# A change to a kernel

A Trainium2 kernel in raw Bass. Each change is traced through the code before it is run; then its result is given, and at the end why.

## The inputs

From the reference program:

~~~python
kernel_name = 'mk_hybrid_d1_jaxref_r8_39ab5f'
~~~

The reference program's inputs, by name, type and shape:

~~~text
L0_attn_a_content: float32 [4, 1024, 128]
L0_attn_a_Wq: float32 [128, 128]
L0_attn_a_Wk: float32 [128, 128]
L0_attn_a_Wv: float32 [128, 128]
L0_attn_b_w_qkv: float32 [384, 128]
L0_attn_b_w_out: float32 [128, 128]
L0_attn_b_b_out: float32 [128]
L0_ffn_router_w: float32 [128, 8]
L0_ffn_expert_bias: float32 [8]
L0_ffn_w1: float32 [8, 128, 128]
L0_ffn_w2: float32 [8, 128, 128]
L0_ffn_w3: float32 [8, 128, 128]
L0_ffn_sw1: float32 [128, 128]
L0_ffn_sw2: float32 [128, 128]
L0_ffn_sw3: float32 [128, 128]
~~~

## The kernel

This version passes the check below. Parts that the changes do not touch are left out, as marked.

~~~python
from contextlib import ExitStack
import numpy as np
import concourse.bass as bass
from concourse import mybir
F32 = mybir.dt.float32
BF16 = mybir.dt.bfloat16
F32R = mybir.dt.float32r
ALU = mybir.AluOpType
ACT = mybir.ActivationFunctionType
AX = mybir.AxisListType
P = 128
B = 4
S = 1024
D = 128
HD = 8
NG = 4
GH = 4
GR = GH * HD
NT = S // P
TILES = B * NT
CHUNK = 512
CT = CHUNK // P
CHUNKS = B * S // CHUNK
HALVES = S // CHUNK
E = 8
NE = E + 1
PRODUCTS = 3
ROWS = PRODUCTS * HD
MAXROW = ROWS
TILE_ROWS = 32
LIMBS = 2
SLOTS = 4
HEADS = NG * GH
EPS = 1e-5
SCALE = float(HD) ** -0.5
DMA = 16
GROUPS = B * NG
SPANS = GROUPS * HALVES
UNITS = CT * HALVES * 2
TOTAL = 2 * SPANS * UNITS
EXP_HEADS = (2, 3, 0, 1)
FFN_UNITS = HALVES * NE
LAYER_UNITS = B * FFN_UNITS
PROB_SLOTS = 4
BANKS = 7
WEIGH_LAG = 2
FILL_AT = 3
LEAD = 30
TURN_AT = 2
X_SLOTS = 3
H3_AT = 3
PACE, LATE_PACE, LATE_FROM = 7, 5, 800
CHAIN = 19
LOADS = 2 * GH
STORES = 3
SCALAR, VECTOR = "read by ScalarE", "read by VectorE"
READER = {"turn": SCALAR, "q": SCALAR, "k": SCALAR, "v": SCALAR, "logits": SCALAR, "h1": SCALAR, "y": SCALAR,
          "exp": SCALAR, "oturn": SCALAR, "omix": SCALAR, "maxima": SCALAR, "sums": SCALAR,
          "qk": VECTOR, "scores": VECTOR, "h3": VECTOR, "mix": VECTOR}
class Buffers:
    pass
def heads_of(unit):
    pair = unit % 2
    return 2 * pair, 2 * pair + 1
def place(p):
    layer, of_layer = divmod(p, SPANS)
    b, of_batch = divmod(of_layer, NG * HALVES)
    half, g = divmod(of_batch, NG)
    return layer * GROUPS + b * NG + g, half
def span_of(n, half):
    layer, b, g = group_of(n)
    return layer * SPANS + (b * HALVES + half) * NG + g
def group_of(n):
    return n // GROUPS, n % GROUPS // NG, n % NG
def masked_after(n):
    return n < GROUPS
def pieces_of(n, j, half, part):
    lo, hi, edge = half * CHUNK, (half + 1) * CHUNK, (j + 1) * P
    if not masked_after(n) or edge <= lo:
        pieces = [("all", lo, hi)]
    elif edge > hi:
        pieces = [("ones", lo, hi)]
    else:
        pieces = [("ones", lo, edge), ("all", edge, hi), ("diagonal", j * P, edge)]
    first = lo + part * (CHUNK // 2)
    cut = [(kind, max(q0, first), min(q1, first + CHUNK // 2)) for kind, q0, q1 in pieces]
    return [piece for piece in cut if piece[1] < piece[2]]
def diagonal(blk):
    n, half = place(blk // NT)
    return masked_after(n) and blk % NT // CT == half
def staged(at, *stages):
    out = {}
    for later, item in stages:
        out.setdefault(at + later, []).append(item)
    return out
def add_side(side, more):
    for at, items in more.items():
        side.setdefault(at, []).extend(items)
def projected_a(c, at):
    return staged(at, (0, ("stats", 0, c)), (1, ("moments", 0, c)), (3, ("apply", 0, c)), (6, ("turn", 0, c)),
                  (7, ("q", 0, c)), (9, ("k", 0, c)), (9, ("low", 0, c)), (9, ("store", 0, c)), (11, ("v", 0, c)))
def projected_b(c, at):
    return staged(at, (0, ("stats", 2, c)), (1, ("moments", 2, c)), (3, ("apply", 2, c)), (8, ("turn", 2, c)),
                  *((10 + 2 * use + i, ("qk", 2, c, use, i)) for use in range(2) for i in range(2)),
                  (14, ("v", 2, c)), (14, ("rotate", 2, c)),
                  (19, ("high", 2, c)), (19, ("low", 2, c)), (19, ("store", 2, c)))
def prepared(layer, c, at):
    return staged(at, (0, ("stats", layer, c)), (1, ("moments", layer, c)), (3, ("apply", layer, c)),
                  (8, ("turn", layer, c)), (11, ("logits", layer, c)))
def chained(layer, c, width, at):
    return staged(at, *((k, ("chain", layer, c, width, k)) for k in range(CHAIN)))
def mixed_heads(c, at):
    return staged(at, (0, ("oturn", c)), (3, ("omix", c)), (5, ("oadd", c)))
def feed_forward(k, at):
    return staged(at, (0, ("h1", k)), (H3_AT, ("h3", k)), (H3_AT + 1, ("product", k)), (H3_AT + 1, ("hidden", k)),
                  (7, ("y", k)), (9, ("gate", k)))
def routed(layer, c, width, at):
    side = {}
    for h in range(width):
        add_side(side, prepared(layer, c + h, at + 3 * h))
    at += 3 * width + 10
    add_side(side, chained(layer, c, width, at))
    return side, at + 10
def woven():
    side = {110: [("bweights",)]}
    for c in range(CT, CHUNKS):
        add_side(side, projected_a(c, 6 + 16 * (c - CT)))
    ready, of_chunk = [], NG * UNITS
    for b in range(B):
        more, at = routed(1, b * HALVES, HALVES, (b + 1) * HALVES * of_chunk + 13)
        add_side(side, more)
        ready += [at] * HALVES
    for c in range(CHUNKS - 1):
        at = (CHUNKS + c + 1) * of_chunk + 12
        add_side(side, mixed_heads(c, at))
        width = HALVES if c < CHUNKS // 2 else 1
        if (c + 1) % width == 0:
            more, at = routed(3, c + 1 - width, width, at + 8 - 3 * (width - 1))
            add_side(side, more)
            ready += [at] * width
    free = 0
    for chunk, at in enumerate(ready):
        for e in range(NE):
            free = max(free, at)
            if free + 9 >= TOTAL:
                break
            add_side(side, feed_forward(chunk * NE + e, free))
            free += PACE if free < LATE_FROM else LATE_PACE
        if chunk < CHUNKS:
            add_side(side, projected_b(chunk, free + 14))
    for p in range(2 * SPANS - 1):
        add_side(side, staged((p + 1) * UNITS + 2 * WEIGH_LAG + 3, (0, ("sums", p)), (2, ("finish", p))))
    return side
def scores_of(unit):
    items = [("scores", unit, i) for i in range(2)]
    if unit % UNITS == UNITS - 1:
        items.append(("combine", unit // UNITS))
    return items
def attention(side):
    items = []
    for p in range(2 * SPANS):
        add_side(side, {(p + 1) * UNITS + TURN_AT + 1 - LEAD: [("maxima", p)]})
    for step in range(TOTAL):
        blk, part = divmod(step, 2)
        if step % UNITS == 0 and step:
            n, half = place(step // UNITS - 1)
            if half == HALVES - 1 and n + SLOTS < 2 * GROUPS:
                items.append(("load", n + SLOTS))
        items += side.get(step, [])
        for k in range(2):
            items.append(("exp", blk, part * 2 + k))
            whole = blk + 1 - WEIGH_LAG
            if part and not k and whole > 0 and whole % NT == 0:
                items.append(("copy", whole // NT - 1))
        if step + LEAD < TOTAL:
            items += scores_of(step + LEAD)
        if part and diagonal(blk):
            items.append(("mask", blk))
        if blk >= WEIGH_LAG:
            items.append(("weigh", blk - WEIGH_LAG, part))
            if part and blk < NG * HALVES * NT and blk % NT == FILL_AT:
                items.append(("fill", blk - WEIGH_LAG))
        else:
            items.append(("warm", blk, part))
    return items
def begun():
    plan = []
    for first in range(0, CT, 2):
        pair = range(first, first + 2)
        plan += [(kind, 0, c) for c in pair for kind in ("stats", "moments")]
        plan += [("apply", 0, c) for c in pair]
        plan += [(kind, 0, c) for c in pair for kind in ("turn", "q", "k", "low", "store")]
        plan += [("v", 0, c) for c in pair]
        plan += [("load", 0)] if not first else [("wsplit",), ("load", 1)]
    side = {6: [("load", 2)], 16: [("load", 3)], UNITS + TURN_AT + 1: [("maxima", 0)]}
    for unit in range(LEAD):
        plan += side.get(unit, []) + scores_of(unit)
    return plan
def ended(done):
    last, p, c = 2 * SPANS * NT, 2 * SPANS - 1, CHUNKS - 1
    items = [("weigh", blk, part) for blk in range(last - WEIGH_LAG, last) for part in range(2)]
    items += [("copy", p), ("sums", p), ("finish", p)]
    units = list(range(done, 2 * LAYER_UNITS))
    late = len(units) - NE
    assert late > 2
    stages = [[("oturn", c)], [("omix", c), ("oadd", c)], [("stats", 3, c), ("moments", 3, c), ("apply", 3, c)],
              [("turn", 3, c)], [("logits", 3, c)], [("chain", 3, c, 1, k) for k in range(CHAIN)]]
    side = {}
    for i, stage in enumerate(stages):
        add_side(side, {1 + i * (late - 1) // len(stages): stage})
    items += [("h1", done), ("h3", done), ("product", done)]
    for i, k in enumerate(units):
        items += side.get(i, [])
        if i + 1 < len(units):
            items += [("h1", k + 1), ("h3", k + 1), ("product", k + 1)]
        items.append(("mix", k))
        if k % NE == NE - 1:
            items.append(("out", k % LAYER_UNITS // NE))
    return items
def make_plan():
    side = woven()
    items = begun() + attention(side)
    units = [item[1] for item in items if item[0] == "h1"]
    for k in range(LAYER_UNITS + NE - 1, len(units), NE):
        items.insert(items.index(("gate", k)) + 1, ("out", k % LAYER_UNITS // NE))
    return items + ended(len(units))
class Counts:
    def __init__(self, plan):
        self.uses = {SCALAR: {}, VECTOR: {}}
        self.ring, self.order = {}, []
        self.kind = {}
        for item in plan:
            if item[0] in READER:
                self.ring[item] = len(self.order)
                self.order.append(item)
                uses = self.uses[READER[item[0]]]
                uses[item] = len(uses)
            of_kind = self.kind.setdefault(item[0], {})
            of_kind[item] = len(of_kind)
        self.turns, self.scaled, self.chains, chained = {}, {}, {}, 0
        for item in plan:
            if item[0] in ("turn", "oturn"):
                self.turns[item] = len(self.turns)
            if item[0] in ("y", "omix"):
                self.scaled[item] = len(self.scaled)
            if item[0] == "chain":
                _, layer, c, width, k = item
                assert chained % CHAIN == k
                for h in range(width):
                    self.chains[(layer, c + h)] = chained // CHAIN
                chained += 1
        self.read = {SCALAR: {}, VECTOR: {}}
        for item in plan:
            held = ("h3", *item[1:]) if item[0] == "product" else item
            if held[0] in READER and item[0] != "h3":
                read = self.read[READER[held[0]]]
                read[held] = len(read)
        added = [("y" if item[0] == "gate" else "omix", *item[1:]) for item in plan if item[0] in ("gate", "oadd")]
        assert added == list(self.scaled)
        self.loads_of_slot = {}
        for item in plan:
            if item[0] == "load":
                slot = item[1] % SLOTS
                self.loads_of_slot[item[1]] = sum(1 for k in self.loads_of_slot if k % SLOTS == slot) + 1
    def use(self, *item):
        return self.uses[READER[item[0]]][item]
    def freed(self, *item):
        return self.read[READER[item[0]]][item]
    def bank(self, *item):
        return self.ring[item] % BANKS
    def held_by(self, *item):
        i = self.ring[item] - BANKS
        return self.order[i] if i >= 0 else None
    def added_before(self, item, plan):
        return sum(1 for other in plan[:plan.index(item)] if other[0] in ("gate", "oadd"))
    def nth(self, *item):
        return self.kind[item[0]][item]
    def readers_of_turn(self, t):
        item = next(item for item, k in self.turns.items() if k == t)
        if item[0] == "oturn":
            return [("omix", item[1])]
        _, layer, c = item
        if layer % 2:
            return [("logits", layer, c)]
        return [("qk", layer, c, 1, 1) if layer else ("k", layer, c), ("v", layer, c)]
def allocate(nc, ctx):
    m = Buffers()
    def sb(name, shape, dt=F32):
        return ctx.enter_context(nc.sbuf_tensor(name, shape, dt))
    m.x = sb("x", [P, TILES * D])
    m.attn = sb("attn", [P, 2, CT * D])
    m.rope = sb("rope", [P, 2, S])
    m.ident = sb("ident", [P, P])
    m.zeros = sb("zeros", [P, P])
    m.w_q = sb("w_q", [P, 2, 2, D])
    m.w_v = sb("w_v", [P, D])
    m.w_out = sb("w_out", [P, D])
    m.b_out = sb("b_out", [P, D])
    m.w_router = sb("w_router", [P, E])
    m.e_bias = sb("e_bias", [P, E])
    m.w2 = sb("w2", [P, NE, D])
    m.w_hi, m.w_lo = (sb(name, [P, 2, NE, D], F32R) for name in ("w_hi", "w_lo"))
    m.gates = sb("gates", [P, TILES, NE])
    m.stats = sb("stats", [P, 2, CT, 6])
    m.mv = sb("mv", [P, 2, CT, 2])
    m.shifted = sb("shifted", [P, 2, CT])
    m.lower = sb("lower", [P, 2, CT])
    m.rstd = sb("rstd", [P, TILES])
    m.expo = sb("expo", [P, CT])
    m.xn = sb("xn", [P, 2, CHUNK])
    m.xt = sb("xt", [P, 2, CHUNK])
    m.x_hi, m.x_lo = (sb(name, [P, X_SLOTS, CHUNK], F32R) for name in ("x_hi", "x_lo"))
    m.limbs = sb("limbs", [P, LIMBS, 2 * CHUNK], F32R)
    m.prod_c = sb("prod_c", [P, 2 * CHUNK])
    m.prod_s = sb("prod_s", [P, 2 * CHUNK])
    m.qx = sb("qx", [P, SLOTS, S], F32R)
    m.kx = sb("kx", [P, SLOTS, S], F32R)
    m.vg = sb("vg", [P, TILES, HEADS, HD + 1])
# ... lines 319 to 327 left out
    m.pdiag = sb("pdiag", [P, 2, GH, P])
    m.sums = sb("sums", [P, S])
    m.recip = sb("recip", [P, NT, GH, 1])
    m.heads = sb("heads", [P, NT, GH, HD])
    m.silu = sb("silu", [P, 2, CHUNK])
    m.first = sb("first", [P, 2, CHUNK])
    m.hid = sb("hid", [P, 2, CHUNK])
    m.scaled = sb("scaled", [P, 2, CHUNK])
    m.logits = sb("logits", [P, 2, NT, E])
    m.room = sb("room", [P, 6, NT, E])
    m.rank = sb("rank", [P, NT, E])
    m.small = sb("small", [P, 4, NT])
    ps_banks = ctx.enter_context(nc.psum_tensor("ps_banks", [P, BANKS, CHUNK], F32))
    ps_sum = ctx.enter_context(nc.psum_tensor("ps_sum", [P, CHUNK], F32))
    m.banks = tuple(ps_banks[:, i, :] for i in range(BANKS))
    m.acc = ps_sum[:, :]
    m.qk_rows = nc.dram_tensor("qk_rows", (B, 2, PRODUCTS, P, S), F32R, kind="Internal").ap()
    return m
def signals(nc, ctx):
    s = Buffers()
    def sem(name):
        return ctx.enter_context(nc.semaphore(name))
# ... lines 350 to 353 left out
    s.cleared, s.constants, s.w_high, s.w_split = (sem(k) for k in ("cleared", "constants", "w_high", "w_split"))
    s.moments, s.stats_done, s.shifted, s.rstd_done, s.xn_done = (
        sem(k) for k in ("moments", "stats_done", "shifted", "rstd_done", "xn_done"))
    s.filled = {SCALAR: sem("filled_scalar"), VECTOR: sem("filled_vector")}
    s.freed = {SCALAR: sem("freed_scalar"), VECTOR: sem("freed_vector")}
    s.x_low, s.product, s.rotated, s.high, s.low = (sem(k) for k in ("x_low", "product", "rotated", "high", "low"))
    s.stored = [sem(f"stored{h}") for h in range(HALVES)]
    s.group_loaded = [sem(f"group_loaded{slot}") for slot in range(SLOTS)]
# ... lines 362 to 364 left out
    s.inverted, s.finished, s.headed = (sem(k) for k in ("inverted", "finished", "headed"))
    s.hidden, s.added, s.mixed = (sem(k) for k in ("hidden", "added", "mixed"))
    s.weighted = sem("weighted")
    s.biased = sem("biased")
    s.step, s.exped, s.gated = (sem(k) for k in ("step", "exped", "gated"))
    s.put = sem("put")
    return s
def tile_cols(tile):
    return slice(tile * D, (tile + 1) * D)
def chunk_cols(c):
    return slice(c * CHUNK, (c + 1) * CHUNK)
def limb_slot(m, layer, c):
    if layer == 0 and c % 2:
        return tuple(buf[:, :].bitcast(F32R) for buf in (m.prod_c, m.prod_s))
    return m.limbs[:, 0, :], m.limbs[:, 1, :]
def whole_qk(m, c):
    return (m.hid if c % 2 else m.silu)[:, :, :].rearrange("p i n -> p (i n)")
def x_slot(counts, layer, c):
    return counts.nth("logits", layer, c) % X_SLOTS
def ffn_unit(k):
    c, e = divmod(k % LAYER_UNITS, NE)
    return 1 + k // LAYER_UNITS * 2, c, e
def sync_program(sp, m, s, a, out, plan, counts):
    def first_loads():
        def x_load(b):
            sp.dma_start(m.x[:, b * NT * D:(b + 1) * NT * D].rearrange("p (t d) -> p t d", d=D),
                         a["x"][b, :, :].rearrange("(t p) d -> p t d", p=P)).then_inc(s.x_loaded[b], DMA)
        for h in range(HALVES):
# ... lines 393 to 407 left out
    def b_weights():
        last = ("k", 0, CHUNKS - 1), ("v", 0, CHUNKS - 1)
        for item in last:
            sp.wait_ge(s.filled[READER[item[0]]], counts.use(*item) + 1)
        for dst, src in ((m.w_q[:, 0, 0, :], a["b_wq"]), (m.w_q[:, 1, 0, :], a["b_wk"]),
                         (m.w_q[:, 0, 1, :], a["b_wq_swapped"]), (m.w_q[:, 1, 1, :], a["b_wk_swapped"]),
                         (m.w_v[:, :], a["b_wv"]), (m.rope[:, :, :], a["rope"])):
            sp.dma_start(dst, src).then_inc(s.b_weights, DMA)
    def store(layer, c):
        b, h = divmod(c, HALVES)
        n = counts.nth("store", layer, c)
        rows = m.qk_rows[b].rearrange("c r p s -> (c r) p s")[:, :, h * CHUNK:(h + 1) * CHUNK].bitcast(F32)
        high, low = (limb.bitcast(F32).rearrange("p (c s) -> p c s", c=2) for limb in limb_slot(m, layer, c))
        sp.wait_ge(s.high, n + 1)
        for r in (slice(0, 4, 3), slice(1, 6, 4)):
            sp.dma_start(rows[r].rearrange("k p s -> p k s"), high).then_inc(s.stored[h], DMA)
        sp.wait_ge(s.low, n + 1)
        sp.dma_start(rows[2:5:2].rearrange("k p s -> p k s"), low).then_inc(s.stored[h], DMA)
    def load(n):
        layer, b, g = group_of(n)
        for h in range(HALVES):
            sp.wait_ge(s.stored[h], DMA * STORES * (counts.nth("store", layer * 2, b * HALVES + h) // HALVES + 1))
        if n >= SLOTS:
            last = ("exp", (span_of(n - SLOTS, HALVES - 1) + 1) * NT - 1, GH - 1)
            sp.wait_ge(s.filled[SCALAR], counts.use(*last) + 1)
        for i, dst in enumerate((m.qx, m.kx)):
            for h in range(GH):
                sp.dma_start(dst[TILE_ROWS * h:TILE_ROWS * h + ROWS, n % SLOTS, :].bitcast(F32),
                             m.qk_rows[b, i, :, g * GR + h:(g + 1) * GR:GH, :].rearrange("c r s -> r c s").bitcast(F32)
                             ).then_inc(s.group_loaded[n % SLOTS], DMA)
    def load_maxima(p):
        n, half = place(p)
        for limb in range(LIMBS):
            sp.wait_ge(s.split, LIMBS * p + limb + 1)
            for h in range(GH):
                row = TILE_ROWS * h + MAXROW + limb
                sp.dma_start(m.qx[row:row + 1, n % SLOTS, half * CHUNK:(half + 1) * CHUNK].bitcast(F32).rearrange(
                    "p (t q) -> p t q", q=P), m.mlimbs[h * CT:(h + 1) * CT, limb, :].bitcast(F32)
                    ).then_inc(s.max_loaded, DMA)
    def store_out(c):
        b, h = divmod(c, HALVES)
        k = LAYER_UNITS + (c + 1) * NE - 1
        if ("mix", k) in counts.kind["mix"]:
            sp.wait_ge(s.mixed, counts.nth("mix", k) + 1)
        else:
            sp.wait_ge(s.added, counts.scaled[("y", k)] + 1)
        rows = out[b, h * CHUNK:(h + 1) * CHUNK, :].rearrange("(t p) d -> p t d", p=P)
        sp.dma_start(rows, m.x[:, chunk_cols(c)].rearrange("p (t d) -> p t d", d=D)).then_inc(s.put, DMA)
    first_loads()
    for kind, *of in plan:
        if kind == "store":
            store(*of)
        elif kind == "load":
            load(*of)
        elif kind == "maxima":
            load_maxima(*of)
        elif kind == "bweights":
# ... lines 465 to 472 left out
def pool_program(pool, m, s, plan, counts):
    def clear():
# ... lines 475 to 479 left out
        pool.wait_ge(s.cleared, 3)
        pool.affine_select(out=m.ident[:, :], in_=m.ident[:, :], compare_op=ALU.not_equal, fill=1.0,
                           base=0, pattern=[[-1, P]], channel_multiplier=1)
        pool.affine_select(out=m.causal[:, :], in_=m.causal[:, :], compare_op=ALU.is_ge, fill=0.0,
                           base=0, pattern=[[1, P]], channel_multiplier=-1)
        pool.memset(m.w01[:, HD:HD + 1], 1.0)
# ... lines 486 to 490 left out
    def split_weights():
        pool.wait_ge(s.raw_weights, DMA * 4)
        pool.tensor_scalar(m.raw_w13[:, 1, :, :], m.raw_w13[:, 1, :, :], 0.5, 0.0, ALU.mult, ALU.add
                           ).then_inc(s.w_high, 1)
        for n in range(2):
            pool.wait_ge(s.w_high, n + 1)
            pool.tensor_scalar(m.w_hi[:, n, :, :], m.raw_w13[:, n, :, :], 1.0, 0.0, ALU.mult, ALU.add
                               ).then_inc(s.w_high, 1)
            pool.wait_ge(s.w_high, n + 2)
            pool.tensor_tensor(m.w_lo[:, n, :, :], m.raw_w13[:, n, :, :], m.w_hi[:, n, :, :].bitcast(F32),
                               ALU.subtract).then_inc(s.w_split, 1)
    def deviations(layer, c):
        i = counts.nth("stats", layer, c)
        pool.wait_ge(s.stats_done, (i + 1) * CT)
        if i >= 2:
            pool.wait_ge(s.rstd_done, i - 1)
        pool.tensor_scalar(m.shifted[:, i % 2, :], m.mv[:, i % 2, :, 1], EPS, 0.0, ALU.add, ALU.add
                           ).then_inc(s.shifted, 1)
        pool.tensor_scalar(m.lower[:, i % 2, :], m.mv[:, i % 2, :, 0], -1.0, 0.0, ALU.mult, ALU.add
                           ).then_inc(s.shifted, 1)
        pool.wait_ge(s.shifted, 2 * (i + 1))
        pool.tensor_tensor(m.rstd[:, c * CT:(c + 1) * CT], m.shifted[:, i % 2, :], m.expo[:, :], ALU.pow
                           ).then_inc(s.rstd_done, 1)
    def apply(layer, c):
        n, i = counts.nth("apply", layer, c), counts.nth("stats", layer, c)
        pool.wait_ge(s.rstd_done, i + 1)
        if n >= 2:
            turned = [item for item in counts.turns if item[0] == "turn"][n - 2]
            pool.wait_ge(s.filled[SCALAR], counts.use(*turned) + 1)
        for t in range(CT):
            tile = c * CT + t
            last = pool.tensor_scalar(m.xn[:, n % 2, t * P:(t + 1) * P], m.x[:, tile_cols(tile)],
                                      m.lower[:, i % 2, t:t + 1], m.rstd[:, tile:tile + 1], ALU.add, ALU.mult)
        last.then_inc(s.xn_done, 1)
    def low_of_x(layer, c):
        slot = x_slot(counts, layer, c)
        t = counts.turns[("turn", layer, c)]
        pool.wait_ge(s.freed[SCALAR], counts.freed("turn", layer, c) + 1)
        pool.tensor_tensor(m.x_lo[:, slot, :], m.xt[:, t % 2, :], m.x_hi[:, slot, :].bitcast(F32),
                           ALU.subtract).then_inc(s.x_low, 1)
    def rotate(layer, c):
        pool.wait_ge(s.product, c + 1)
        pool.tensor_tensor(m.prod_c[:, :], m.prod_c[:, :], m.prod_s[:, :], ALU.add).then_inc(s.rotated, 1)
    def low_limb(layer, c):
        n = counts.nth("store", layer, c)
        high, low = limb_slot(m, layer, c)
        pool.wait_ge(s.high, n + 1)
        if layer == 0:
            pool.wait_ge(s.freed[SCALAR], counts.freed("k", layer, c) + 1)
        source = m.prod_c[:, :] if layer else whole_qk(m, c)
        pool.tensor_tensor(low, source, high.bitcast(F32), ALU.subtract).then_inc(s.low, 1)
    def split_max(p):
        pool.wait_ge(s.freed[SCALAR], counts.freed("maxima", p) + 1)
        if p:
            pool.wait_ge(s.max_loaded, DMA * LIMBS * GH * p)
        pool.tensor_scalar(m.mlimbs[:, 0, :], m.turned_max[:, :], 1.0, 0.0, ALU.mult, ALU.add).then_inc(s.split, 1)
        pool.wait_ge(s.split, LIMBS * p + 1)
        pool.tensor_tensor(m.mlimbs[:, 1, :], m.turned_max[:, :], m.mlimbs[:, 0, :].bitcast(F32), ALU.subtract
                           ).then_inc(s.split, 1)
    def mask(blk):
        d = counts.nth("mask", blk)
        pool.wait_ge(s.freed[SCALAR], counts.freed("exp", blk, GH - 1) + 1)
        if d >= 2:
            earlier = [item for item in counts.kind["mask"]][d - 2][1]
            pool.wait_ge(s.weighed, earlier + 1)
        at = blk % CT * P
        pool.tensor_tensor(m.pdiag[:, d % 2, :, :], m.probs[:, blk % PROB_SLOTS, :, at:at + P],
                           m.causal[:, :].unsqueeze(1).to_broadcast([P, GH, P]), ALU.mult).then_inc(s.masked, 1)
    def finish(p):
        n, half = place(p)
        _, b, g = group_of(n)
        c, turn = b * HALVES + half, slice(p % 2 * CT, (p % 2 + 1) * CT)
        src = m.sums[:, p % 2 * CHUNK:(p % 2 + 1) * CHUNK].rearrange("p (t h r) -> p t h r", t=CT, h=GH)
        if masked_after(n):
            dst = m.heads[:, turn, :, :]
        else:
            if c >= 2:
                pool.wait_ge(s.filled[SCALAR], counts.use("oturn", c - 2) + 1)
            dst = m.attn[:, c % 2, :].rearrange("p (t n h d) -> p t n h d", t=CT, n=NG, h=GH)[:, :, g, :, :]
        pool.wait_ge(s.inverted, p + 1)
        pool.tensor_tensor(dst, src[:, :, :, 0:HD], m.recip[:, turn, :, :].to_broadcast([P, CT, GH, HD]), ALU.mult
                           ).then_inc(s.finished, 1)
        if masked_after(n):
# ... lines 574 to 576 left out
    def first_into_hidden(k):
        pool.wait_ge(s.freed[VECTOR], counts.freed("h3", k) + 1)
        pool.wait_ge(s.freed[SCALAR], counts.freed("h1", k) + 1)
        pool.tensor_tensor(m.hid[:, k % 2, :], m.hid[:, k % 2, :], m.first[:, k % 2, :], ALU.mult
                           ).then_inc(s.hidden, 1)
    def add_gated(k):
        layer, c, e = ffn_unit(k)
# ... lines 584 to 587 left out
        for t in range(CT):
            part = m.scaled[:, i % 2, t * D:(t + 1) * D]
            last = pool.tensor_scalar(part, part, m.gates[:, c * CT + t, e:e + 1], 0.0, ALU.mult, ALU.add)
        last.then_inc(s.weighted, 1)
        x = m.x[:, chunk_cols(c)]
        pool.wait_ge(s.weighted, k + 1)
        pool.tensor_tensor(x, x, m.scaled[:, i % 2, :], ALU.add).then_inc(s.added, 1)
    def add_scaled(item, c):
        i = counts.scaled[item]
        x = m.x[:, chunk_cols(c)]
        pool.wait_ge(s.freed[SCALAR], counts.freed(*item) + 1)
        if i:
            pool.wait_ge(s.added, i)
        pool.tensor_tensor(x, x, m.scaled[:, i % 2, :], ALU.add).then_inc(s.added, 1)
    def add_bias(c):
        x = m.x[:, chunk_cols(c)].rearrange("p (t d) -> p t d", d=D)
        pool.wait_ge(s.added, counts.scaled[("y", (c + 1) * NE - 1)] + 1)
        pool.wait_ge(s.other_weights, DMA * 6)
        pool.wait_ge(s.xn_done, counts.nth("apply", 2, c) + 1)
        pool.wait_ge(s.stats_done, (counts.nth("stats", 2, c) + 1) * CT)
        pool.tensor_tensor(x, x, m.b_out[:, :].unsqueeze(1).to_broadcast([P, CT, D]), ALU.add).then_inc(s.biased, 1)
    clear()
    for kind, *of in plan:
        if kind == "wsplit":
            split_weights()
        elif kind == "moments":
            deviations(*of)
        elif kind == "v" and of[0] == 2:
            add_bias(of[1])
        elif kind == "logits":
            low_of_x(*of)
        elif kind == "rotate":
            rotate(*of)
        elif kind == "low":
            low_limb(*of)
        elif kind == "maxima":
            split_max(*of)
        elif kind == "mask":
            mask(*of)
        elif kind == "apply":
            apply(*of)
        elif kind == "finish":
            finish(*of)
        elif kind == "hidden":
            first_into_hidden(*of)
        elif kind == "gate":
            add_gated(*of)
        elif kind == "oadd":
            pool.wait_ge(s.biased, of[0] + 1)
            add_scaled(("omix", *of), of[0])
def scalar_program(act, m, s, plan, counts):
    def take(item):
        act.wait_ge(s.filled[SCALAR], counts.use(*item) + 1)
        return m.banks[counts.bank(*item)]
    def turn(item):
        bank = take(item)
        t = counts.turns[item]
        if t >= 2:
            for reader in counts.readers_of_turn(t - 2):
                act.wait_ge(s.filled[READER[reader[0]]], counts.use(*reader) + 1)
            done = [k for k in counts.turns if k[0] == "turn" and k[1] % 2 and counts.turns[k] <= t - 2]
            if done:
                act.wait_ge(s.x_low, len(done))
        if item[0] == "oturn" or item[1] % 2 == 0:
            act.activation(m.xt[:, t % 2, :], bank, ACT.Copy).then_inc(s.freed[SCALAR], 1)
            return
        layer, c = item[1:]
        act.activation(m.xt[:, t % 2, :], bank, ACT.Copy)
        before = (counts.nth("logits", layer, c) - X_SLOTS + 1) * NE - 1
        if before >= 0:
            act.wait_ge(s.filled[VECTOR], counts.use("h3", before) + 1)
        act.activation(m.x_hi[:, x_slot(counts, layer, c), :], bank, ACT.Copy).then_inc(s.freed[SCALAR], 1)
    def high_limb(c):
        n = counts.nth("store", 2, c)
        act.wait_ge(s.stored[(n - 1) % HALVES], DMA * STORES * ((n - 1) // HALVES + 1))
        act.wait_ge(s.rotated, c + 1)
        act.activation(m.limbs[:, 0, :], m.prod_c[:, :], ACT.Copy).then_inc(s.high, 1)
    def split_qk(i, c):
        bank = take(("qk"[i], 0, c))
        cols = slice(i * CHUNK, (i + 1) * CHUNK)
        if i == 0 and c >= 2:
            act.wait_ge(s.stored[c % HALVES], DMA * STORES * (c // HALVES))
            act.wait_ge(s.low, c - 1)
        high = act.activation(limb_slot(m, 0, c)[0][:, cols], bank, ACT.Copy)
        if i:
            high.then_inc(s.high, 1)
        act.activation(whole_qk(m, c)[:, cols], bank, ACT.Copy).then_inc(s.freed[SCALAR], 1)
    def values(layer, c):
        bank = take(("v", layer, c)).rearrange("p (t n d h) -> p t n h d", t=CT, n=NG, h=GH)
        act.wait_ge(s.constants, 1)
        if layer == 2:
            act.wait_ge(s.weighed, (c // HALVES + 1) * HALVES * NG * NT)
        for n in range(NG):
            last = act.activation(m.vg[:, c * CT:(c + 1) * CT, n * GH:(n + 1) * GH, 0:HD], bank[:, :, n, :, :], ACT.Copy)
        last.then_inc(s.freed[SCALAR], 1)
    def exponent(blk, k):
        bank = take(("exp", blk, k))
        if k == 0:
            if blk >= PROB_SLOTS:
                act.wait_ge(s.weighed, blk - PROB_SLOTS + 1)
            elif blk >= 2:
                act.wait_ge(s.w_split, 2)
        act.activation(m.probs[:, blk % PROB_SLOTS, EXP_HEADS[k], :], bank, ACT.Exp, scale=SCALE
                       ).then_inc(s.freed[SCALAR], 1)
    def copy_sums(p):
        act.wait_ge(s.weighed, NT * (p + 1))
        if p >= 2:
            act.wait_ge(s.finished, p - 1)
        act.activation(m.sums[:, p % 2 * CHUNK:(p % 2 + 1) * CHUNK], m.acc, ACT.Copy).then_inc(s.acc_copied, 1)
    def keep_turned_sums(p):
        bank = take(("sums", p))
        act.activation(m.sums[:, p % 2 * CHUNK:(p % 2 + 1) * CHUNK], bank, ACT.Copy).then_inc(s.freed[SCALAR], 1)
    def keep_turned_max(p):
        bank = take(("maxima", p))
        if p:
            act.wait_ge(s.split, LIMBS * p)
        act.activation(m.turned_max[:, :], bank[0:GH * CT, 0:P], ACT.Copy).then_inc(s.freed[SCALAR], 1)
    def keep_logits(layer, c):
        bank = take(("logits", layer, c))
        b, h = divmod(c, HALVES)
        same = [i for of, i in counts.chains.items() if of[1] % (2 * HALVES) == c % (2 * HALVES)
                and i < counts.chains[(layer, c)]]
        if same:
            act.wait_ge(s.gated, same[-1] + 1)
        act.activation(m.logits[:, b % 2, h * CT:(h + 1) * CT, :].rearrange("p t e -> p (t e)"), bank[:, 0:CT * E],
                       ACT.Copy).then_inc(s.freed[SCALAR], 1)
    def chain_exp(layer, c, width):
        i = counts.chains[(layer, c)]
        act.wait_ge(s.step, CHAIN * i + 2)
        act.activation(m.room[:, 0, 0:width * CT, :], m.room[:, 0, 0:width * CT, :], ACT.Exp).then_inc(s.exped, 1)
    def keep_first(k):
        bank = take(("h1", k))
        if k >= 2:
            act.wait_ge(s.freed[VECTOR], counts.freed("h3", k - 2) + 1)
        if ("hidden", k) in counts.kind["hidden"]:
            act.activation(m.silu[:, k % 2, :], bank, ACT.Tanh, scale=0.5)
            if k >= 2:
                act.wait_ge(s.hidden, k - 1)
            act.activation(m.first[:, k % 2, :], bank, ACT.Copy).then_inc(s.freed[SCALAR], 1)
        else:
            act.activation(m.silu[:, k % 2, :], bank, ACT.Silu).then_inc(s.freed[SCALAR], 1)
    def mixed(item):
        bank = take(item)
        i = counts.scaled[item]
        if i >= 2:
            act.wait_ge(s.added, i - 1)
        act.activation(m.scaled[:, i % 2, :], bank, ACT.Copy).then_inc(s.freed[SCALAR], 1)
    for item in plan:
        kind, *of = item
        if kind in ("turn", "oturn"):
            turn(item)
        elif kind == "high":
            high_limb(of[1])
        elif kind in ("q", "k"):
            split_qk("qk".index(kind), of[1])
        elif kind == "v":
            values(*of)
        elif kind == "exp":
            exponent(*of)
        elif kind == "copy":
            copy_sums(*of)
        elif kind == "logits":
            keep_logits(*of)
        elif kind == "sums":
            keep_turned_sums(*of)
        elif kind == "maxima":
            keep_turned_max(*of)
        elif kind == "chain" and of[3] == 1:
            chain_exp(*of[:3])
        elif kind == "h1":
            keep_first(*of)
        elif kind in ("y", "omix"):
            mixed(item)
def vector_program(dve, m, s, plan, counts):
    def take(item):
        dve.wait_ge(s.filled[VECTOR], counts.use(*item) + 1)
        return m.banks[counts.bank(*item)]
    def statistics(layer, c):
        i = counts.nth("stats", layer, c)
        b = c // HALVES
        if layer == 0:
            dve.wait_ge(s.x_loaded[b] if b else s.x_first[c], DMA)
        elif layer == 1:
            dve.wait_ge(s.headed, (c + 1) * NG)
        elif layer == 2:
            dve.wait_ge(s.added, counts.scaled[("y", (c + 1) * NE - 1)] + 1)
        else:
            dve.wait_ge(s.added, counts.scaled[("omix", c)] + 1)
        if i >= 2:
            dve.wait_ge(s.rstd_done, i - 1)
        for t in range(CT):
            dve.bn_stats(m.stats[:, i % 2, t, :], m.x[:, tile_cols(c * CT + t)]).then_inc(s.moments, 1)
    def moments(layer, c):
        i = counts.nth("stats", layer, c)
        dve.wait_ge(s.moments, (i + 1) * CT)
        for t in range(CT):
            dve.bn_aggr(m.mv[:, i % 2, t, :], m.stats[:, i % 2, t, :]).then_inc(s.stats_done, 1)
    def rope_product(layer, c, use, i):
        bank = take(("qk", layer, c, use, i))
        dve.wait_ge(s.b_weights, DMA * 6)
        n = counts.nth("store", layer, c)
        if use == 0 and i == 0:
            dve.wait_ge(s.low, n)
            if c == 0:
# ... lines 792 to 797 left out
        dve.tensor_tensor(dst, bank, m.rope[:, use, h * CHUNK:(h + 1) * CHUNK], ALU.mult
                          ).then_inc(s.freed[VECTOR], 1)
        if use and i:
            dve.wait_ge(s.freed[VECTOR], counts.freed("qk", layer, c, use, i) + 1)
            dve.sem_inc(s.product, 1)
    def take_max(unit, k):
        bank = take(("scores", unit, k))
        i, half = divmod(unit % UNITS // 2, HALVES)
        col = heads_of(unit)[k] * CT + i
        dve.tensor_reduce(m.negmax[:, unit // UNITS % 2, half, col:col + 1], bank, AX.X, ALU.max, negate=True
                          ).then_inc(s.freed[VECTOR], 1)
    def combine(p):
        dve.wait_ge(s.freed[VECTOR], counts.freed("scores", (p + 1) * UNITS - 1, 1) + 1)
        if p:
            dve.wait_ge(s.filled[SCALAR], counts.use("maxima", p - 1) + 1)
        dve.tensor_tensor(m.lowest[:, :], m.negmax[:, p % 2, 0, :], m.negmax[:, p % 2, 1, :], ALU.min
                          ).then_inc(s.combined, 1)
    def invert(p):
        turn = slice(p % 2 * CT, (p % 2 + 1) * CT)
        dve.wait_ge(s.freed[SCALAR], counts.freed("sums", p) + 1)
        if p >= 2:
            dve.wait_ge(s.finished, p - 1)
        src = m.sums[:, p % 2 * CHUNK:(p % 2 + 1) * CHUNK].rearrange("p (t h r) -> p t h r", t=CT, h=GH)
        dve.reciprocal(m.recip[:, turn, :, :], src[:, :, :, HD:HD + 1]).then_inc(s.inverted, 1)
    def gated_hidden(k):
        bank = take(("h3", k))
        if k >= 2:
            tail = ("mix", k - 2) in counts.kind["mix"]
            done = ("mix", k - 2) if tail else ("y", k - 2)
            dve.wait_ge(s.filled[READER[done[0]]], counts.use(*done) + 1)
        dve.wait_ge(s.freed[SCALAR], counts.freed("h1", k) + 1)
        if ("hidden", k) in counts.kind["hidden"]:
            dve.scalar_tensor_tensor(m.hid[:, k % 2, :], m.silu[:, k % 2, :], 1.0, bank, ALU.add, ALU.mult
                                     ).then_inc(s.freed[VECTOR], 1)
        else:
            dve.scalar_tensor_tensor(m.hid[:, k % 2, :], m.silu[:, k % 2, :], 2.0, bank, ALU.mult, ALU.mult
                                     ).then_inc(s.freed[VECTOR], 1)
    def add_mixed(k):
        bank = take(("mix", k))
        layer, c, e = ffn_unit(k)
        dve.wait_ge(s.gated, counts.chains[(layer, c)] + 1)
        dve.wait_ge(s.constants, 1)
        dve.wait_ge(s.added, counts.added_before(("mix", k), plan))
        i = counts.nth("mix", k)
        if i:
# ... lines 843 to 850 left out
        dve.sem_inc(s.freed[VECTOR], 1)
    def chain(layer, c, width, k):
        i = counts.chains[(layer, c)]
        tiles = width * CT
        logits = m.logits[:, c // HALVES % 2, c % HALVES * CT:c % HALVES * CT + tiles, :]
        prob, sel, eq, hot, sel2, hot2 = (m.room[:, n, 0:tiles, :] for n in range(6))
        small, rank = m.small[:, :, 0:tiles], m.rank[:, 0:tiles, :]
        def wide(n):
            return small[:, n, :].unsqueeze(2).to_broadcast([P, tiles, E])
# ... lines 860 to 867 left out
        if CHAIN * i + k:
            dve.wait_ge(s.step, CHAIN * i + k)
        src, out = (sel, hot) if k < 12 else (sel2, hot2)
        if k == 0:
# ... lines 872 to 883 left out
        elif k in (6, 12):
            done = dve.tensor_reduce(small[:, 2, :], src, AX.X, ALU.max)
        elif k in (7, 13):
            done = dve.tensor_tensor(eq, src, wide(2), ALU.is_equal)
        elif k in (8, 14):
            done = dve.tensor_tensor(eq, eq, rank, ALU.mult)
        elif k in (9, 15):
            done = dve.tensor_reduce(small[:, 3, :], eq, AX.X, ALU.max)
        elif k in (10, 16):
# ... lines 893 to 897 left out
        else:
            done = dve.tensor_tensor(m.gates[:, c * CT:c * CT + tiles, 0:E], hot, prob, ALU.mult)
        done.then_inc(s.step, 1)
        if k == CHAIN - 1:
            dve.wait_ge(s.step, CHAIN * (i + 1))
            dve.sem_inc(s.gated, 1)
    dve.memset(m.acc, 0.0).then_inc(s.acc_cleared, 1)
    for item in plan:
# ... lines 906 to 924 left out
def tensor_program(pe, m, s, plan, counts):
    def bank_of(item):
        holder = counts.held_by(*item)
        if holder:
            pe.wait_ge(s.freed[READER[holder[0]]], counts.freed(*holder) + 1)
        return m.banks[counts.bank(*item)]
    def turn(layer, c):
        i = counts.nth("apply", layer, c)
        pe.wait_ge(s.xn_done, i + 1)
        bank = bank_of(("turn", layer, c))
        for t in range(CT):
            last = pe.transpose(bank[:, t * P:(t + 1) * P], m.xn[:, i % 2, t * P:(t + 1) * P], m.ident[:, :])
        last.then_inc(s.filled[SCALAR], 1)
    def turn_heads(c):
        pe.wait_ge(s.finished, SPANS + (c + 1) * NG)
        bank = bank_of(("oturn", c))
        for t in range(CT):
            last = pe.transpose(bank[:, t * P:(t + 1) * P], m.attn[:, c % 2, t * D:(t + 1) * D], m.ident[:, :])
        last.then_inc(s.filled[SCALAR], 1)
    def queries_keys(layer, c, use, i):
        t = counts.turns[("turn", layer, c)]
        pe.wait_ge(s.freed[SCALAR], counts.freed("turn", layer, c) + 1)
        pe.wait_ge(s.b_weights, DMA * 6)
        pe.matmul(bank_of(("qk", layer, c, use, i)), m.w_q[:, i, use, :], m.xt[:, t % 2, :], start=True, stop=True
                  ).then_inc(s.filled[VECTOR], 1)
    def query_or_key(i, c):
        t = counts.turns[("turn", 0, c)]
        pe.wait_ge(s.freed[SCALAR], counts.freed("turn", 0, c) + 1)
        pe.wait_ge(s.a_weights, DMA * 3)
        pe.matmul(bank_of(("qk"[i], 0, c)), m.w_q[:, i, 0, :], m.xt[:, t % 2, :], start=True, stop=True
                  ).then_inc(s.filled[SCALAR], 1)
    def values(layer, c):
        t = counts.turns[("turn", layer, c)]
        bank = bank_of(("v", layer, c))
        for k in range(CT):
            last = pe.matmul(bank[:, k * D:(k + 1) * D], m.xt[:, t % 2, k * P:(k + 1) * P], m.w_v[:, :],
                             start=True, stop=True, skip_group_check=True)
        last.then_inc(s.filled[SCALAR], 1)
    def scores(unit, k):
        p = unit // UNITS
        n, qhalf = place(p)
# ... lines 966 to 973 left out
        pe.matmul(bank_of(("scores", unit, k)), m.qx[rows, n % SLOTS, tile * P:(tile + 1) * P],
                  m.kx[rows, n % SLOTS, half * CHUNK:(half + 1) * CHUNK], start=True, stop=True
                  ).then_inc(s.filled[VECTOR], 1)
    def turn_max(p):
        pe.wait_ge(s.combined, p + 1)
        bank = bank_of(("maxima", p))
        pe.transpose(bank[0:GH * CT, 0:P], m.lowest[:, :], m.ident[:, :]).then_inc(s.filled[SCALAR], 1)
    def turn_sums(p):
        pe.wait_ge(s.acc_copied, p + 1)
        bank = bank_of(("sums", p))
        for t in range(CT):
            at = p % 2 * CT + t
            last = pe.transpose(bank[:, t * P:(t + 1) * P], m.sums[:, at * P:(at + 1) * P], m.ident[:, :])
        last.then_inc(s.filled[SCALAR], 1)
    def exponent(blk, k):
        p, j = divmod(blk, NT)
        n, half = place(p)
        h = EXP_HEADS[k]
        rows = slice(TILE_ROWS * h, TILE_ROWS * h + MAXROW + LIMBS)
        if j == 0 and k == 0:
            pe.wait_ge(s.max_loaded, DMA * LIMBS * GH * (p + 1))
        bank = bank_of(("exp", blk, k))
        pe.matmul(bank, m.kx[rows, n % SLOTS, j * P:(j + 1) * P],
                  m.qx[rows, n % SLOTS, half * CHUNK:(half + 1) * CHUNK], start=True, stop=True
                  ).then_inc(s.filled[SCALAR], 1)
    def warm(blk, part):
        pe.wait_ge(s.acc_cleared, 1)
        for t in range(2):
            pe.matmul(m.acc[:, t * P:(t + 1) * P], m.zeros[:, :], m.ident[:, :], start=True, stop=True,
                      skip_group_check=True)
    def fill():
        for t in range(CT):
            pe.matmul(m.acc[:, t * P:(t + 1) * P], m.zeros[:, :], m.ident[:, :], start=False, stop=False,
                      skip_group_check=True)
    def weigh(blk, part):
        p, j = divmod(blk, NT)
        n, half = place(p)
        _, b, g = group_of(n)
        if part == 0:
            pe.wait_ge(s.freed[SCALAR], counts.freed("exp", blk, GH - 1) + 1)
            if j == 0 and blk:
                pe.wait_ge(s.acc_copied, p)
# ... lines 1016 to 1029 left out
    def router(layer, c):
        t = counts.turns[("turn", layer, c)]
        pe.wait_ge(s.freed[SCALAR], counts.freed("turn", layer, c) + 1)
        pe.wait_ge(s.other_weights, DMA * 6)
        bank = bank_of(("logits", layer, c))
        for k in range(CT):
            last = pe.matmul(bank[:, k * E:(k + 1) * E], m.xt[:, t % 2, k * P:(k + 1) * P], m.w_router[:, :],
                             start=True, stop=True, skip_group_check=True)
        last.then_inc(s.filled[SCALAR], 1)
    def hidden(k, w, dst):
        layer, c, e = ffn_unit(k)
        slot = x_slot(counts, layer, c)
        x_hi, x_lo = m.x_hi[:, slot, :], m.x_lo[:, slot, :]
        for i, (weights, x) in enumerate(((m.w_hi, x_hi), (m.w_hi, x_lo), (m.w_lo, x_hi))):
            last = pe.matmul(dst, weights[:, w, e, :], x, start=i == 0, stop=i == 2)
        return last
    def first_hidden(k):
        layer, c, e = ffn_unit(k)
        pe.wait_ge(s.x_low, counts.nth("logits", layer, c) + 1)
        pe.wait_ge(s.w_split, 2)
        hidden(k, 0, bank_of(("h1", k))).then_inc(s.filled[SCALAR], 1)
    def second_hidden(k):
        hidden(k, 1, bank_of(("h3", k))).then_inc(s.filled[VECTOR], 1)
    def mix_experts(kind, k):
        e = k % NE
        if ("hidden", k) in counts.kind["hidden"]:
            pe.wait_ge(s.hidden, k + 1)
        else:
            pe.wait_ge(s.freed[VECTOR], counts.freed("h3", k) + 1)
        pe.wait_ge(s.other_weights, DMA * 6)
        bank = bank_of((kind, k))
        for t in range(CT):
            last = pe.matmul(bank[:, t * D:(t + 1) * D], m.hid[:, k % 2, t * P:(t + 1) * P], m.w2[:, e, :],
                             start=True, stop=True, skip_group_check=True)
        last.then_inc(s.filled[READER[kind]], 1)
    def mix_heads(c):
        t = counts.turns[("oturn", c)]
        pe.wait_ge(s.freed[SCALAR], counts.freed("oturn", c) + 1)
        bank = bank_of(("omix", c))
        for k in range(CT):
            last = pe.matmul(bank[:, k * D:(k + 1) * D], m.xt[:, t % 2, k * P:(k + 1) * P], m.w_out[:, :],
                             start=True, stop=True, skip_group_check=True)
        last.then_inc(s.filled[SCALAR], 1)
# ... lines 1073 to 1080 left out
        elif kind in ("q", "k"):
# ... lines 1082 to 1104 left out
        elif kind in ("y", "mix"):
# ... lines 1106 to 1109 left out
    plan = make_plan()
# ... lines 1111 to 1116 left out
        def _(sp):
            sync_program(sp, m, s, a, out, plan, counts)
        @block.gpsimd
        def _(pool):
            pool_program(pool, m, s, plan, counts)
        @block.scalar
        def _(act):
            scalar_program(act, m, s, plan, counts)
        @block.vector
        def _(dve):
            vector_program(dve, m, s, plan, counts)
        @block.tensor
        def _(pe):
            tensor_program(pe, m, s, plan, counts)
# ... lines 1131 to 1145 left out
def _rope_tables():
    half = HD // 2
    inv = (1.0 / 10000.0 ** (np.arange(0, HD, 2, dtype=np.float32) / np.float32(HD))).astype(np.float32)
    angle = (np.arange(S, dtype=np.float32)[:, None] * inv[None, :]).astype(np.float32).astype(np.float64)
    cos, sin = np.cos(angle).T, np.sin(angle).T
    rows = np.stack([np.concatenate([cos, cos]), np.concatenate([-sin, sin])])
    rows = np.broadcast_to(rows[:, None, :, None, :], (2, NG, 2 * half, GH, S)).reshape(2, P, S)
    return np.ascontiguousarray(rows.transpose(1, 0, 2)).astype(np.float32)
def kernel(**inputs):
    import concourse.bacc as bacc
    from concourse.bass_utils import run_bass_kernel_spmd
    nc = bacc.Bacc("TRN2", target_bir_lowering=False, num_devices=1)
    arrays = {f"in_{k}": np.ascontiguousarray(v) for k, v in _layout({k: np.asarray(v) for k, v in inputs.items()}).items()}
    arrays["in_rope"] = _rope_tables()
    args = {k[3:]: nc.dram_tensor(k, v.shape, F32, kind="ExternalInput").ap() for k, v in arrays.items()}
    out = nc.dram_tensor("out_dram", (B, S, D), F32, kind="ExternalOutput").ap()
    build(nc, args, out)
    r = run_bass_kernel_spmd(nc, [arrays], core_ids=[0])
    return r.results[0]["out_dram"]
~~~

## The check

Each version is built for the chip and then run in the instruction-level simulator with its race detector on. The run must end, and the outputs must be finite and agree with the reference within bounds. A version can fail by a data race, a semaphore race, a deadlock, NaN or inf, wrong values, a read of memory that it has not written, or a refusal by the build. The simulator fills memory that was never written with NaN and refuses most reads of bytes that still belong to an earlier tile.

## Change 1, to the kernel above

~~~diff
--- before.py
+++ after.py
@@ -48,7 +48,12 @@
 LEAD = 30
 TURN_AT = 2
 X_SLOTS = 3
-H3_AT = 3
+H3_AT, PRODUCT_AT = 3, 3
+WEIGHT = {"exp": (11, 49), "scores": (11, 60), "h1": (85, 100), "h3": (85, 0), "y": (95, 50), "mix": (95, 90),
+          "turn": (50, 80), "q": (95, 100), "k": (95, 100), "v": (95, 100), "qk": (95, 69), "logits": (95, 20),
+          "oturn": (50, 50), "omix": (100, 50), "maxima": (20, 25), "sums": (55, 50)}
+OTHER_WORK = {"weigh": (50, 0, 0), "copy": (0, 50, 0), "high": (0, 107, 0), "stats": (0, 0, 120), "moments": (0, 0, 60),
+              "combine": (0, 0, 33), "finish": (0, 0, 25), "chain": (0, 0, 20), "product": (0, 0, 69)}
 PACE, LATE_PACE, LATE_FROM = 7, 5, 800
 CHAIN = 19
 LOADS = 2 * GH
@@ -112,7 +117,7 @@
 def mixed_heads(c, at):
     return staged(at, (0, ("oturn", c)), (3, ("omix", c)), (5, ("oadd", c)))
 def feed_forward(k, at):
-    return staged(at, (0, ("h1", k)), (H3_AT, ("h3", k)), (H3_AT + 1, ("product", k)), (H3_AT + 1, ("hidden", k)),
+    return staged(at, (0, ("h1", k)), (H3_AT, ("h3", k)), (PRODUCT_AT, ("product", k)), (H3_AT + 1, ("hidden", k)),
                   (7, ("y", k)), (9, ("gate", k)))
 def routed(layer, c, width, at):
     side = {}
@@ -227,12 +232,10 @@
 class Counts:
     def __init__(self, plan):
         self.uses = {SCALAR: {}, VECTOR: {}}
-        self.ring, self.order = {}, []
+        self.banks, self.holders = {}, {}
         self.kind = {}
         for item in plan:
             if item[0] in READER:
-                self.ring[item] = len(self.order)
-                self.order.append(item)
                 uses = self.uses[READER[item[0]]]
                 uses[item] = len(uses)
             of_kind = self.kind.setdefault(item[0], {})
@@ -249,6 +252,7 @@
                 for h in range(width):
                     self.chains[(layer, c + h)] = chained // CHAIN
                 chained += 1
+        self.give_banks(plan)
         self.read = {SCALAR: {}, VECTOR: {}}
         for item in plan:
             held = ("h3", *item[1:]) if item[0] == "product" else item
@@ -267,10 +271,31 @@
     def freed(self, *item):
         return self.read[READER[item[0]]][item]
     def bank(self, *item):
-        return self.ring[item] % BANKS
+        return self.banks[item]
     def held_by(self, *item):
-        i = self.ring[item] - BANKS
-        return self.order[i] if i >= 0 else None
+        return self.holders[item]
+    def give_banks(self, plan):
+        tensor, busy, bank_of = 0, {SCALAR: 0, VECTOR: 0}, {}
+        free, holder = [0] * BANKS, [None] * BANKS
+        for item in plan:
+            if item[0] in READER:
+                bank = min(range(BANKS), key=lambda k: free[k])
+                self.banks[item], self.holders[item] = bank, holder[bank]
+                fill, read = WEIGHT[item[0]]
+                tensor = max(tensor, free[bank]) + fill
+                holder[bank] = item
+                if item[0] == "h3":
+                    free[bank] = 10 ** 9
+                    bank_of[item[1]] = bank
+                else:
+                    reader = READER[item[0]]
+                    busy[reader] = free[bank] = max(busy[reader], tensor) + read
+            elif item[0] in OTHER_WORK:
+                more = OTHER_WORK[item[0]]
+                tensor, busy[SCALAR] = tensor + more[0], busy[SCALAR] + more[1]
+                busy[VECTOR] = max(busy[VECTOR], tensor if item[0] == "product" else 0) + more[2]
+                if item[0] == "product":
+                    free[bank_of[item[1]]] = busy[VECTOR]
     def added_before(self, item, plan):
         return sum(1 for other in plan[:plan.index(item)] if other[0] in ("gate", "oadd"))
     def nth(self, *item):
~~~

### Trace

1. The diff, hunk by hunk.
   - Constants: `PRODUCT_AT = 3` is added beside `H3_AT`, with the time tables `WEIGHT` and `OTHER_WORK`.
   - `feed_forward`: `product` moves from offset 4 to offset 3, the step of `h3`. `hidden` stays at 4. This touches `hid`, the h3 bank and `freed[VECTOR]`.
   - `Counts.__init__`: `ring` and `order` give way to `banks` and `holders`, and `give_banks(plan)` is called.
   - `bank` and `held_by`: they now look up the dictionaries.
   - `give_banks`: picks one of 7 PSUM banks per filled item by modelled free time.
   No buffer, semaphore or shape is added.

2. Names. `READER` has 16 kinds: turn, q, k, v, logits, h1, y, exp, oturn, omix, maxima, sums, qk, scores, h3, mix. `WEIGHT` has the same 16, so no lookup fails. Each item in the plan is the full tuple, for example `("exp", blk, k)`. `bank_of(item)` calls `counts.held_by(*item)`, which rebuilds that tuple, so the key matches. `give_banks` uses `READER` and the tables only, so running before `self.read` is built is harmless. No printed line still reads `ring` or `order`; the left-out lines of the program functions cannot be checked for it.

3. First trips. `free = [0]*7`, `holder = [None]*7`. The first filled item is turn of chunk 0: bank 0, free at 50+80 = 130 plus the earlier VectorE work only where it applies. The next item, q, takes bank 1, because `min` returns the first zero. Every read cost other than h3's is positive, and h3 is given 10**9, so the first seven items take banks 0 to 6 with holder None. The eighth takes the earliest modelled bank and carries its real last holder. The order is right: `holder[bank]` is recorded before it is overwritten.

4. Does a wrong model time allow an overwrite? The time only chooses a bank. PE still executes `pe.wait_ge(s.freed[READER[holder[0]]], counts.freed(*holder) + 1)` on the actual previous holder. ScalarE's reads of filled banks each increment `freed[SCALAR]` once, in plan order, and DVE's likewise; the indices come from the same plan. The Trainium skill states that the ScalarE and VectorE queues are strict FIFO, so count n+1 covers the n+1st read. Earlier holders are covered because the last holder's fill waited for them. A bank conflict would need a fill beside an unfinished read, and this wait excludes it.

5. The h3 bank. At h3 `free[bank] = 10 ** 9`, and only `product` sets a finite time. Does `freed("h3", k)` get asked for before it can happen? `staged` with offsets 3 and 3 yields `h3, product` adjacently in one list, and `ended` also writes h1, h3, product in a row. Thus at most one bank is locked, and six remain. `freed` indexes h3 at the position of `product`, which is where `gated_hidden` reads. A later holder wait thus names an earlier plan item.

6. Does the earlier product stall or race? `gated_hidden(k)` waits for `y` of k-2. At pace 5, y(k-2) lies at free-10+7 = free-3, while product(k) lies at free+3; at pace 7 it is free-7. Both are earlier in the plan. It also waits for `freed("h1", k)`, at offset 0. `keep_first(k)` waits for h3 of k-2, at free-7 or sooner. Pool `hidden` at offset 4 waits for the h3 count of k itself and follows. In the tail, product(k+1) needs mix(k-1), which was appended one round earlier. The `hid` and `silu` protections are all explicit waits, so none hung on the fixed ring.

7. SBUF reuse that the old seven-deep ring may have ordered silently. `xt` waits for readers' fills and `x_low`. `xn` waits for the turn fill. `probs` waits for `weighed`. `lowest` waits for the maxima fill. `scaled` waits for `added`. `logits` waits for `gated`. `x_hi` waits for the h3 fill. Each names its producer directly, so a changed bank order removes none.

8. Deadlock. If every read depends only on earlier plan items, any earlier holder is safe, since engines walk the plan in order. Is there a read that depends on a later item? `copy` is one: it is inserted after `exp(blk, 2)` when `blk-1` is a multiple of 8, and `copy_sums(p)` waits for `weighed >= 8(p+1)`. For p=0, blk=9, that is weigh(7, part 1), appended at the end of the same step 19. Between them PE must issue exp(9,3), two scores and weigh(7,1). ScalarE reads exp(9,3) only after copy. If one of those scores took exp(9,3)'s bank, PE would wait for ScalarE and ScalarE for PE.

9. That choice, tried with numbers. Let exp(9,2) be filled with PE at t: its bank frees at t+60 or later. `copy` adds 50 and exp(9,3) adds 49, so its bank frees about 99 after exp(9,2)'s. The first score takes exp(9,2)'s bank or an earlier one. For the second to take exp(9,3)'s, the five other banks must all free later, and ScalarE-held ones free earlier, since its modelled time only grows. So all five must be VectorE-held with the next completion about 160 away. Queued scores free 60 apart, so an ordinary queue offers one first. Even product (69) plus a score (60) is 129.

10. Could `stats` (120) plus a score (60) open that gap at a step of 16p+19? Layer-0 stats fall at step 6 mod 16 and layer-1 stats at 13 and 0. Layer-3 stats for a pair fall at 1 and 4, with moments at 2 and 5. With stats at 1, the scores of steps 1 and 2 give only four banks behind it, so a fifth held bank and an exact start of the stats gap are needed together. Layer-2 stats follow `free` and are not fixed mod 16. The collision is not excluded for every trip by hand, but it needs a narrow coincidence. In the last trip, `ended` places `copy` after all weighs, so no such cycle exists there.

11. Other reads against later items: `turn` waits for readers of t-2; in `begun` v0 and v1 precede turn 2. `split_qk` waits for the limb two chunks back. `keep_turned_max` waits for the previous split. `exponent` waits for weigh(blk-4), two blocks earlier in the plan. These close.

12. PSUM contents. `hidden` issues its three accumulating matmuls together, the first with `start=True`. Other fills start their own groups, and readers take only the filled part, such as `bank[0:GH * CT, 0:P]`. `m.acc` is outside the seven. The previous bank contents therefore do not matter.

13. Weighing. Races and wrong data close through the real-holder wait. The riskiest new access is a score fill during the `copy` step; the line choosing `min(range(BANKS), key=lambda k: free[k])` sends it to an earlier bank in the ordinary case. A deadlock there is the remaining possibility. The forecast is a pass.

Verdict before the run: it passes the check (chance of passing: 86 in 100).

### Result

The version deadlocked.

~~~text
DeadlockException: Deadlock detected!
simulate(): machine quiescent with 42 timeline(s) still parked — deadlock:
  core 0 I-11739: parked on SemWait { wait: SyncWait { sync_type: semaphore, id: 120, ant_name: Some("filled_vector"), wait_mode: sem_ge_imm, wait_value: Some(356), wait_reg: None }, receive_overhead_ns: 7 }
  core 0 I-1532: parked on SemWait { wait: SyncWait { sync_type: semaphore, id: 121, ant_name: Some("freed_scalar"), wait_mode: sem_ge_imm, wait_value: Some(346), wait_reg: None }, receive_overhead_ns: 8 }
  core 0 I-19497: parked on SemWait { wait: SyncWait { sync_type: semaphore, id: 121, ant_name: Some("freed_scalar"), wait_mode: sem_ge_imm, wait_value: Some(346), wait_reg: None }, receive_overhead_ns: 29 }
[cut]
~~~

## Trying a fix

Step 8's cycle, at p=8, step 147: DVE's 356 is `("scores", 177, 1)`; both 346 waits need `("exp", 73, 3)` read, being PE's refill for that score and Pool's `mask(73)`. Step 10 omitted chunk 1's moments at step 145. `copy` must follow its `weigh`.

~~~diff
--- before.py
+++ after.py
@@ -175,7 +175,4 @@
         for k in range(2):
             items.append(("exp", blk, part * 2 + k))
-            whole = blk + 1 - WEIGH_LAG
-            if part and not k and whole > 0 and whole % NT == 0:
-                items.append(("copy", whole // NT - 1))
         if step + LEAD < TOTAL:
             items += scores_of(step + LEAD)
@@ -186,4 +183,7 @@
             if part and blk < NG * HALVES * NT and blk % NT == FILL_AT:
                 items.append(("fill", blk - WEIGH_LAG))
+            whole = blk + 1 - WEIGH_LAG
+            if part and whole % NT == 0:
+                items.append(("copy", whole // NT - 1))
         else:
             items.append(("warm", blk, part))
~~~

ScalarE now reads `("exp", 73, 3)` before `copy_sums(8)`, so a score may take that bank and `weigh(71, 1)` still follows. The next `weigh` with `j == 0` keeps its `acc_copied` wait, and `sums` comes four steps later, so the accumulator stays guarded. The modelled times shift and later banks may differ; the other printed reads wait on earlier plan items. A wait in a left-out line is the remaining risk. Chance of passing: 90 in 100.

The patched version passed the check.

The run confirms that moving `copy` behind the last `exp` of its step and behind its `weigh` removes the deadlock; it was not run on a chip. The try's "must follow" is too strict: the first kernel passes with `copy` ahead of its `weigh`, and a place right after `("exp", 73, 3)` would break this cycle too. It does not confirm which engine holds each wait on 346: the message names none, so PE and Pool are inferred. ScalarE's own wait on `weighed` is not in the part of the message that is shown, and the line that raises `weighed` is left out. The patch cures the fault and keeps the bank chooser and `PRODUCT_AT`, giving up only the early place of `copy`. `give_banks` still models no wait of `copy` on PE.

## Why change 1 failed

The rule follows from the printed waits: a bank's previous holder must be readable without PE work that comes later than the refill. Before the change the fixed ring kept it: the second score of a `copy` step refilled the bank of the item seven fills back, at step 147 `("exp", 73, 0)`, which is read before the copy.

A chip would hang too: the Trainium skill states in-order ScalarE and matmul issue.

The trace in hindsight. Step 8 had the exact cycle. Steps 9 and 10 let it go: "needs a narrow coincidence". Step 9 assumed "an ordinary queue offers one first" without running the chooser at any `copy` step. It also missed that `exp(9,3)` may take the bank of `exp(9,2)` itself: the first score can then take the one VectorE bank that frees in time, and the second is left with the bank of `exp(9,3)`.

Step 10 listed layer-1 stats at 13 and 0 modulo 16, then tested only layer 3. For the first two chunks these are steps 141 and 144, with moments one step later. Each chunk adds 120 + 60 = 180 to modelled VectorE time. The tables also charge VectorE 120 a step for two scores, against 98 for ScalarE's two exponents, so VectorE banks back up. That likely made a ScalarE bank the earliest free. The moments of step 145 cannot have mattered: for the collision the five other banks must hold the last five scores before unit 177, and the oldest, `("scores", 174, 1)`, got its modelled free time at step 144. The exact modelled times were not run by hand.

Step 4 is true for overwrites, but its wait is the edge that closes the cycle. Step 13 then rested on "the ordinary case" with step 10 still open. The patched version needs no such estimate for `copy`, since its weigh now stands before it in the plan.

To carry over. When bank assignment changes, check at each in-order wait on later PE work (here `copy`) that no fill issued before that work can take the bank of an item read after the wait; a time model that omits the wait does not exclude it.
